# A change to a kernel

A Trainium2 kernel in Tile. Each change is traced through the code before it is run; then its result is given, and at the end why.

## The kernel

This version passes the check below. Parts that the changes do not touch are left out, as marked.

~~~python
import math
from contextlib import ExitStack
from types import SimpleNamespace
import numpy as np
import concourse.bass as bass
import concourse.tile as tile
from concourse import bass_isa, mybir
from concourse._compat import with_exitstack
from concourse.masks import make_identity
F32 = mybir.dt.float32
F32R = mybir.dt.float32r
BF16 = mybir.dt.bfloat16
FP8 = mybir.dt.float8e4
I32 = mybir.dt.int32
AF = mybir.ActivationFunctionType
ALU = mybir.AluOpType
AX = mybir.AxisListType
P = 128
NT = 16
NG = 4
GT = 4
GN = GT * P
UT = 2
UN = UT * P
S = 64
EPS = 1e-5
NEG = -1.0e30
ROUND = 12582912.0
DT = 0.1
COLS = [
# ... lines 31 to 40 left out
COL_AT = {}
for _name, _n in COLS:
    COL_AT[_name] = sum(n for _, n in COLS[: len(COL_AT)])
NCOL = sum(n for _, n in COLS)
SINGLE = ("L1_ffn_b_h2", "L1_ffn_shared_weight")
FOURFOLD = ("L1_ffn_b_r1", "L1_ffn_b_h1")
def col(K, name, i=0):
    at = COL_AT[name] + i
    return K.cols[:, at : at + 1]
BANKS = {"s": 2, "t": 2, "c1": 1, "c2": 1, "g": 1, "n": 1}
def bank(K, tag, shape, dt=F32):
    if tag == "c":
        K.cturn = not K.cturn
        tag = "c2" if K.cturn else "c1"
    if tag == "1":
        tag = "c1"
    if tag == "2":
        tag = "c2"
    return K.ps.tile(shape, dt, tag=tag, name=f"{tag}_ps", bufs=BANKS[tag])
class Task:
    def __init__(self, steps):
        self.steps = steps
    def step(self):
        return next(self.steps, StopIteration) is not StopIteration
    def finish(self):
        while self.step():
            pass
def interleave(K, units, depth=2, lag=1, rate=1):
# ... lines 69 to 84 left out
class Later:
    def __init__(self, K):
        self.__dict__.update(K=K, nc=self, vector=self)
    def __setattr__(self, name, value):
        setattr(self.K, name, value)
    def __getattr__(self, name):
        K = self.__dict__["K"]
        if hasattr(K, name):
            return getattr(K, name)
        if not hasattr(K.nc.vector, name) or name in ENGINES:
            return getattr(K.nc, name)
        def call(*args, **kwargs):
            step = getattr(K.nc.vector, name)(*args, **kwargs)
            in_turn(K, [K.mark, step])
            return step
        return call
ENGINES = ("vector", "scalar", "gpsimd", "tensor", "sync")
def ln_moments(K, pool, xg):
    nc = K.nc
    n = xg.shape[1]
    st = pool.tile([P, n, 6], F32, name="ln_st")
    mv = pool.tile([P, n, 2], F32, name="ln_mv")
    for t in range(n):
        nc.vector.bn_stats(st[:, t, :], xg[:, t, :])
        nc.vector.bn_aggr(mv[:, t, :], st[:, t, :])
    return mv
def rsqrt(K, pool, v, name):
    out = pool.tile(list(v.shape), F32, name=name)
    K.nc.gpsimd.tensor_tensor(out, v, K.neghalf.to_broadcast(list(v.shape)), ALU.pow)
    return out
def ln_stats(K, pool, xg):
    mv = ln_moments(K, pool, xg)
    rs = pool.tile([P, xg.shape[1]], F32, name="ln_rs")
    K.nc.vector.tensor_scalar(rs, mv[:, :, 1], EPS, None, ALU.add)
    return mv, rsqrt(K, pool, rs, "ln_rstd")
def ln_twice(K, pool, mv):
    rs = pool.tile([P, mv.shape[1]], F32, name="ln_rs2")
    K.nc.vector.tensor_scalar(rs, mv[:, :, 1], 1.0 + EPS, EPS * EPS, ALU.mult, ALU.add)
    return rsqrt(K, pool, rs, "ln_r2")
def ln_apply(K, out, xg, mv, rstd):
    for t in range(xg.shape[1]):
        step = K.nc.vector.tensor_scalar(
            out[:, t, :], xg[:, t, :], mv[:, t, 0:1], rstd[:, t : t + 1], ALU.subtract, ALU.mult
        )
    return step
def normed(K, pool, xg, name, tag=""):
    mv, rstd = ln_stats(K, pool, xg)
    xn = pool.tile(list(xg.shape), F32, name=name, tag=tag or name)
    K.normed = ln_apply(K, xn, xg, mv, rstd)
    return xn
def turned(K, src, tag, dt=F32):
    n = src.shape[1]
    ps = bank(K, tag, [P, n, P], dt)
    for t in range(n):
        K.nc.tensor.transpose(ps[:, t, :], src[:, t, :], K.identr if dt == F32R else K.ident)
    return ps.rearrange("p t k -> p (t k)")
def split(K, pool, src, name, engine=None, bufs=None, after=None):
    nc = K.nc
    hi = pool.tile(list(src.shape), F32R, name=f"{name}_hi", bufs=bufs)
    lo = pool.tile(list(src.shape), F32R, name=f"{name}_lo", bufs=bufs)
    first = nc.vector.tensor_copy(hi, src)
    if after:
        in_turn(K, [after, first])
    if not isinstance(K, Later):
        K.mark = first
    (engine or nc.gpsimd).tensor_tensor(lo, src, hi.bitcast(F32), ALU.subtract)
    return hi, lo
def load_split(K, pool, name, shape, src, tmp, tag, after=None, minus=None):
    raw = tmp.tile(shape, F32, name=f"{name}_raw", tag=tag)
    for part, place in src(raw) if callable(src) else ((raw, src),):
        K.nc.sync.dma_start(part, place)
    if minus is not None:
        K.nc.scalar.mul(raw[:, minus, :], raw[:, minus, :], -1.0)
    return split(K, pool, raw, name, after=after)
def mm3(K, ps, w, x, start, stop):
    for i, (a, b) in enumerate(((0, 0), (1, 0), (0, 1))):
        K.nc.tensor.matmul(ps, w[a], x[b], start=start and i == 0, stop=stop and i == 2)
def both(pair, fn):
    return fn(pair[0]), fn(pair[1])
def bias_row(K, pool, terms, name, tag="n"):
    nc = K.nc
    ps = bank(K, tag, [P, P])
    for i, (vec, mat) in enumerate(terms):
        nc.tensor.matmul(
            ps, vec.to_broadcast([P, P]), mat, start=(i == 0), stop=(i == len(terms) - 1)
        )
    row = pool.tile([P, P], F32, name=name)
    nc.vector.tensor_copy(row, ps)
    return row
def top2(K, pool, lg, below, name):
# ... lines 175 to 178 left out
    for i in range(2):
        m = pool.tile([P, n], F32, name=f"{name}_m{i}")
        nc.vector.tensor_reduce(m, lg, AX.X, ALU.max)
        s = pool.tile(full, F32, name=f"{name}_s{i}")
        nc.vector.tensor_tensor(s, lg, m.unsqueeze(2).to_broadcast(full), ALU.is_equal)
        nc.vector.tensor_tensor(s, s, K.rank.unsqueeze(1).to_broadcast(full), ALU.mult)
        ms = pool.tile([P, n], F32, name=f"{name}_ms{i}")
        nc.vector.tensor_reduce(ms, s, AX.X, ALU.max)
        hot = pool.tile(full, F32, name=f"{name}_hot{i}")
        nc.vector.tensor_tensor(hot, s, ms.unsqueeze(2).to_broadcast(full), ALU.is_equal)
        if i == 0:
            rest = pool.tile(full, F32, name=f"{name}_rest")
# ... lines 191 to 195 left out
def constants(K, pool):
    nc = K.nc
    K.ident = pool.tile([P, P], F32, name="ident")
    make_identity(nc, K.ident)
    K.neghalf = pool.tile([P, 1], F32, name="neghalf")
    nc.vector.memset(K.neghalf, -0.5)
def later_constants(K, pool):
    nc = K.nc
    K.identb = pool.tile([P, P], BF16, name="identb")
    nc.vector.tensor_copy(K.identb, K.ident)
    K.identr = pool.tile([P, P], F32R, name="identr")
    nc.vector.tensor_copy(K.identr, K.ident)
    K.half = pool.tile([P, NCOL], F32, name="half_cols")
    nc.vector.tensor_scalar(K.half, K.cols, 0.5, None, ALU.mult)
    K.pair_mask = pool.tile([P, GT, P], BF16, name="pair_mask")
# ... lines 211 to 213 left out
    K.rank = pool.tile([P, 8], F32, name="rank")
# ... lines 215 to 219 left out
def l0_products(K, out, left, right, hf):
    ps = [bank(K, tag, [P, 4, P]) for tag in ("s", "t")]
    for j in range(4):
        for r in range(2):
            rows = slice(r * S, (r + 1) * S)
            K.nc.tensor.matmul(ps[r][:, j, :], left[rows, 4 * hf + j, :], right[rows, 4 * hf + j, :], start=True, stop=True)
    for r in range(2):
        out(ps[r], hf, r)
def l0_xattn(K):
    nc, tc, ins = K.nc, K.tc, K.ins
    with (
        tc.tile_pool(name="l0x_w", bufs=1, reuse_waits="tile") as wp,
        tc.tile_pool(name="l0x_g", bufs=2, reuse_waits="tile") as gp,
        tc.tile_pool(name="l0x_t", bufs=L0_BUFS, reuse_waits="tile") as tp,
    ):
        C = SimpleNamespace(gp=gp, tp=tp, tok={}, keys={}, G={})
        C.A = tuple(wp.tile([P, 16, P], F32R, name=f"A_{n}") for n in ("hi", "lo"))
        C.N = wp.tile([P, 16, P], F32, name="N")
        with tc.tile_pool(name="first", bufs=1, side="right", reuse_waits="tile") as first:
            l0_load(K, C, 0)
            w = {n: first.tile([P, 8, P], F32, name=n) for n in ("WqT", "WkT", "WvT", "Wo")}
            from_dram = {n: ins[f"L0_xattn_{n}"].rearrange("(c p) d -> p c d", p=P) for n in w}
            half = [slice(4 * hf, 4 * hf + 4) for hf in range(2)]
            gains = wp.tile([P, 2, P], F32, name="gains")
# ... lines 244 to 252 left out
            def take_A(ps, hf, r):
                hi, lo = (heads(a, hf, r) for a in C.A)
                scale = 1.0 / math.sqrt(64.0)
                nc.scalar.activation(hi, ps, AF.Copy, scale=scale)
                nc.vector.scalar_tensor_tensor(lo, ps, scale, hi.bitcast(F32), ALU.mult, ALU.subtract)
# ... lines 258 to 268 left out
        K.cols = K.load(K.const, "cols", [P, NCOL], ins["cols"])
# ... lines 270 to 272 left out
def l0_load(K, C, q):
    tok = C.tok[q] = C.gp.tile([P, GT, P], F32, name="kv_tok")
    for rows, name, queue in ((slice(0, S), "ctx_1024", K.nc.sync), (slice(S, P), "x", K.nc.scalar)):
        batches = K.ins[name].rearrange("(b s) d -> s b d", s=S)
        queue.dma_start(tok[rows, :, :], batches[:, GT * q : GT * (q + 1), :])
def l0_inputs(K, C, q):
    nc, gp = K.nc, C.gp
    tok = C.tok[q]
    mv = ln_moments(K, gp, tok)
    rs = gp.tile([P, GT], F32, name="ln_rs")
# ... lines 283 to 289 left out
    kvT = gp.tile(full, F32, name="kvT", bufs=3)
    ps = bank(K, "1", full)
# ... lines 292 to 296 left out
    C.keys[q] = (kvT, latp, tokp)
def l0_project(K, C, q, n, tag="g"):
    nc = K.nc
    if n == 0:
        C.G[q] = C.gp.tile([P, 4, 16, S], F32, name="G")
    ps = bank(K, tag, [P, 2, 4, S])
    for i in range(2):
        mm3(K, ps[:, i, :, :], both(C.A, lambda a: a[:, 2 * n + i, :]), C.keys[q][1], True, True)
    nc.scalar.copy(C.G[q][:, :, 2 * n : 2 * n + 2, :], ps.rearrange("p h b s -> p b h s"))
def l0_unit(K, C, q, t, hf, b):
# ... lines 307 to 310 left out
    G = C.G[q]
# ... lines 312 to 315 left out
    if (hf, b) == (0, 0):
        C.Ct = C.gp.tile([P, 16, P], F32, name="Ct", bufs=1)
    Ct = C.Ct
    ps = bank(K, "s", [P, 4, P])
# ... lines 320 to 322 left out
    nm = tp.tile([P, 4], F32, name="nm")
    K.mark = nc.vector.tensor_reduce(nm, ps, AX.X, ALU.max, negate=True)
    e = tp.tile([P, 4, P], F32, name="e")
    rs = tp.tile([P, 4], F32, name="rs")
# ... lines 327 to 339 left out
    ps = bank(K, "t", [P, 4, P])
    for j in range(4):
        nc.tensor.transpose(ps[:, j, :], e[:, j, :], K.ident)
    hi = tp.tile([P, 4, P], F32R, name="pT_hi", bufs=2)
    lo = tp.tile([P, 4, P], F32R, name="pT_lo", bufs=2)
# ... lines 345 to 347 left out
    ps = bank(K, "1", [P, 8, S])
# ... lines 349 to 352 left out
        ps = bank(K, "g", [P, P])
# ... lines 354 to 359 left out
MOE_AT = 28
L0_RATE = 3
def mid_begin(K):
    nc, tc = K.nc, K.tc
    K.mid = ExitStack()
    wp = K.midw = K.mid.enter_context(tc.tile_pool(name="mid_w", bufs=1, side="right", reuse_waits="tile"))
    K.midp = K.mid.enter_context(tc.tile_pool(name="mid", bufs=1, side="right", reuse_waits="tile"))
    K.behind.append(Task(mid_weights(K, wp, K.midp)))
def mid_weights(K, wp, gp):
# ... lines 369 to 372 left out
    K.w1 = wp.tile([P, 512], F32R, name="w1")
# ... lines 374 to 376 left out
    K.w2 = wp.tile([P, 4, P], F32, name="w2")
    nc.vector.tensor_scalar(K.w2, q, -128.0, 0.25, ALU.add, ALU.mult)
    nc.gpsimd.tensor_tensor(K.w2, K.w2, s, ALU.mult)
    K.b2 = bias_row(K, wp, [(col(K, "L0_ffn_fc2_bias"), K.ident)], "b2")
    nc.vector.tensor_scalar(K.b2, K.b2, 0.5, None, ALU.mult)
    yield
    all3 = gp.tile([P, 3, P], F32, name="w3", tag="d")
# ... lines 384 to 386 left out
    K.Wo1 = K.load(wp, "Wo1", [P, P], K.ins["L1_xattn_Wo"])
    scale = 1.0 / math.sqrt(128.0)
    K.A1 = wp.tile([P, P], F32, name="A1")
    K.c1 = wp.tile([P, 1], F32, name="c1")
    ps = bank(K, "n", [P, 3, P])
# ... lines 392 to 395 left out
    K.N1 = wp.tile([P, P], F32, name="N1")
# ... lines 397 to 399 left out
    K.bo1 = bias_row(K, wp, [(col(K, "L1_xattn_bv"), K.Wo1), (col(K, "L1_xattn_bo"), K.ident)], "bo1")
    yield from range(MOE_AT)
    yield from l1_ffn_weights(Later(K), K.moe_3, gp)
def mid_group(K, g):
    nc, gp = K.nc, K.midp
    xg = K.x[g]
    full = [P, GT, P]
    def tile(tag, shape=full, dt=F32, bufs=None):
        return gp.tile(shape, dt, tag=tag, name=tag, bufs=bufs)
    ctx = tile("ctx")
    nc.sync.dma_start(ctx, K.tokens(K.ins["ctx_1024"], g))
    ps = turned(K, ctx, "n")
    K.ctxT[g] = K.const.tile([P, GN], F32, name=f"ctxT{g}")
# ... lines 413 to 418 left out
    ps = turned(K, h, "n")
    hT = tile("b", [P, GN])
    hi, lo = tile("c", [P, GN], F32R), tile("d", [P, GN], F32R)
    nc.scalar.activation(hi, ps, AF.Identity, bias=col(K, "L0_ffn_ln_beta"), scale=col(K, "L0_ffn_ln_gamma"))
    nc.vector.tensor_scalar(hT, ps, col(K, "L0_ffn_ln_gamma"), col(K, "L0_ffn_ln_beta"), ALU.mult, ALU.add)
    nc.gpsimd.tensor_tensor(lo, hT, hi.bitcast(F32), ALU.subtract)
    yield
    rs = gp.tile([P, GT], F32, name="ln_rs")
    nc.vector.tensor_scalar(rs, mv[:, :, 1], EPS, None, ALU.add)
    xn = tile("a")
    ln_apply(K, xn, xg, mv, rsqrt(K, gp, rs, "ln_rstd"))
    nc.gpsimd.tensor_tensor(xn, xn, K.b2.unsqueeze(1).to_broadcast(full), ALU.add)
    nc.gpsimd.tensor_tensor(xg, xg, xn, ALU.add)
    y = tile("y", [P, 4, GN])
    for c in range(4):
        ps = bank(K, W1_TAGS[c % len(W1_TAGS)], [P, GN])
        for i, part in enumerate((hi, lo)):
            nc.tensor.matmul(ps, K.w1[:, c * P : (c + 1) * P], part, start=(i == 0), stop=(i == 1))
        th = tile("ba"[c % 2], [P, GN])
        nc.scalar.activation(th, ps, AF.Tanh, bias=half_col(K, "L0_ffn_fc1_bias", c), scale=half_col(K, "L0_ffn_fc1_scales", c))
        nc.scalar.activation(y[:, c, :], ps, AF.Identity, bias=col(K, "L0_ffn_fc1_bias", c), scale=col(K, "L0_ffn_fc1_scales", c))
        nc.vector.scalar_tensor_tensor(y[:, c, :], th, 1.0, y[:, c, :], ALU.add, ALU.mult)
        yield
    ps = bank(K, "n", full)
# ... lines 443 to 448 left out
    ps = turned(K, qn, "n")
# ... lines 450 to 452 left out
    ps = bank(K, "n", [P, GN])
    nc.tensor.matmul(ps, K.A1, qT, start=True, stop=True)
    G = tile("c", [P, GN])
    nc.scalar.activation(G, ps, AF.Identity, bias=K.c1)
    nc.gpsimd.tensor_tensor(xg, xg, K.bo1.unsqueeze(1).to_broadcast(full), ALU.add)
    yield
    ps = bank(K, "n", full)
# ... lines 460 to 463 left out
    ps = bank(K, "n", full)
    nc.tensor.matmul(ps, K.identb, K.pair_mask, start=True, stop=False)
# ... lines 466 to 468 left out
    nm = gp.tile([P, GT], F32, name="m_nm")
    nc.vector.tensor_reduce(nm, ps, AX.X, ALU.max, negate=True)
    e = tile("d")
    rs = gp.tile([P, GT], F32, name="m_rs")
    for t in range(GT):
        nc.scalar.activation(e[:, t, :], ps[:, t, :], AF.Exp, bias=nm[:, t : t + 1], accum_out=rs[:, t : t + 1])
    nc.vector.reciprocal(rs, rs)
    yield
    ps = turned(K, e, "n")
# ... lines 478 to 480 left out
    ps = bank(K, "n", [P, GN])
# ... lines 482 to 484 left out
    CT = tile("c", [P, GN])
    nc.scalar.copy(CT, ps)
    yield
    ps = bank(K, "n", full)
# ... lines 489 to 495 left out
def l1_ffn_weights(K, pool, tmp):
    nc, ins = K.nc, K.ins
    K.rt = tmp.tile([P, GT, P], F32R, name="rt")
    nc.gpsimd.memset(K.rt.bitcast(F32), 0.0)
    nc.gpsimd.tensor_copy(K.rt, K.rt.bitcast(F32))
    K.w_r1 = K.load(K.moe_r, "w_r1", [P, 32], ins["L1_ffn_w_r1"])
    K.w_r2 = K.load(K.moe_r, "w_r2", [P, 32], ins["L1_ffn_w_r2"])
    K.w_h2 = K.load(pool, "w_h2", [P, 4], ins["L1_ffn_w_h2"])
    K.w_h1 = K.load(pool, "w_h1", [P, 32], ins["L1_ffn_w_h1"])
    K.sw = pool.tile([P, 1], F32, name="sw")
    nc.scalar.activation(K.sw, half_col(K, "L1_ffn_shared_weight"), AF.Tanh)
    nc.vector.tensor_scalar(K.sw, K.sw, 0.5, 0.5, ALU.mult, ALU.add)
    K.rw = pool.tile([P, 1], F32, name="rw")
    nc.vector.tensor_scalar(K.rw, K.sw, -0.5, 0.5, ALU.mult, ALU.add)
    at = COL_AT["L1_ffn_b_r2"]
    K.br2 = bias_row(K, K.moe_r, [(K.cols[:, at : at + 1], K.ident)], "br2")
    yield
    K.w1p = load_split(K, K.moe_1, "w1e", [P, 2, 512], K.chunks(ins["L1_ffn_expert_w1"]), tmp, "y", minus=1)
    yield
    halves = [slice(r * S, (r + 1) * S) for r in range(2)]
    K.ws1p = load_split(
        K, K.moe_1, "ws1", [P, 2, P], lambda raw: [(raw[:, :, half], K.chunks(ins["L1_ffn_w_s1"])) for half in halves],
        tmp, "b", minus=1,
    )
    K.ws2p = load_split(K, pool, "ws2", [P, 384], lambda raw: [(raw[half, :], ins["L1_ffn_w_s2"]) for half in halves], tmp, "c")
    at = COL_AT["L1_ffn_b_s1"]
    K.bs1 = pool.tile([P, 1], F32, name="bs1")
    for half in halves:
        nc.sync.dma_start(K.bs1[half, :], ins["cols"][0:S, at : at + 1])
    K.wf1 = K.load(pool, "wf1", [P, 256], ins["L1_ffn_w_f1"])
    yield
    hi = K.b2p = pool.tile([P, 2, 384], F32R, name="b2r_hi")
    nc.gpsimd.memset(hi.bitcast(F32), 0.0)
    nc.gpsimd.tensor_copy(hi, hi.bitcast(F32))
    raw = K.load(tmp, "a", [P, 384], ins["b2r"])
    for k, own in enumerate(halves):
        low = slice(64 * k + 32, 64 * k + 64)
        nc.vector.tensor_copy(hi[own, k, :], raw[own, :])
        nc.vector.tensor_tensor(hi[low, k, :], raw[low, :], hi[low, k, :].bitcast(F32), ALU.subtract)
    K.selp = K.moe_1.tile([P, 10, P], F32R, name="selp")
# ... lines 536 to 538 left out
    for i, tag in enumerate(("b", "c")):
        chunks = slice(i * 3, (i + 1) * 3)
        raw = K.load(tmp, tag, [P, 3, P], sel[:, chunks, :])
        n = 3 if i == 0 else 1
        for k, own in enumerate(halves):
            nc.vector.tensor_copy(K.selp[own, 4 * k + 3 * i : 4 * k + 3 * i + n, :], raw[own, :n, :])
    nc.vector.tensor_copy(K.selp[:, 8:10, :], raw[:, 1:3, :])
    yield
    row = bias_row(K, pool, [(col(K, "L1_ffn_integration_weight"), K.ident)], "iw")
    nc.vector.tensor_scalar(row, row, 0.5, None, ALU.mult)
    raw = K.load(tmp, "d", [P, 2, P], K.chunks(ins["L1_ffn_w_f2"]))
    K.wf2 = pool.tile([P, 2, P], F32, name="wf2")
    nc.gpsimd.tensor_tensor(K.wf2, raw, row.unsqueeze(1).to_broadcast([P, 2, P]), ALU.mult)
    yield
    K.bf2 = bias_row(K, pool, [(col(K, "L1_ffn_b_f2"), K.ident)], "bf2")
    nc.vector.tensor_tensor(K.bf2, K.bf2, row, ALU.mult)
    yield
    K.w2p = load_split(K, K.moe_2, "w2e", [P, 4, 384], K.chunks(ins["L1_ffn_expert_w2"]), tmp, "y")
EARLY_TAGS = "t"
ROUTER_TAGS = "22"
W1_TAGS = "n"
LATE_TAGS = "n"
HSPLIT = lambda nc: nc.scalar.copy
# ... lines 562 to 564 left out
PREP_AT = 12
EARLY_CTX = (0, 1)
# ... lines 567 to 569 left out
MH_BUFS = 2
MASK_BUFS = 4
T_BUFS = 2
G_BUFS = 3
W_LAST = 1
E_LATER = 0
E_TAGS = "nn"
HVM = 2
PAD1 = 48
PAD2 = 128
STEP_BUFS = 2
F1_BUFS = 2
CTX_TAGS = "tt"
def half_col(K, name, i=0):
    at = COL_AT[name] + i
    return K.half[:, at : at + 1]
def l1_ffn(K, ctx):
    nc, tc = K.nc, K.tc
    with ExitStack() as stack:
        mp = [stack.enter_context(tc.tile_pool(name=f"l1f_m{i}", bufs=1, reuse_waits="tile")) for i in range(MASK_BUFS)]
        C = SimpleNamespace(mp=mp)
        units = [Task(l1_ffn_unit(K, C, g, u)) for g in range(NG) for u in range(GT // UT)]
        tail = K.behind.pop()
        while K.behind:
# ... lines 594 to 597 left out
        with (
            tc.tile_pool(name="l1f_p", bufs=G_BUFS, reuse_waits="tile") as C.pp,
            tc.tile_pool(name="l1f_g", bufs=2, reuse_waits="tile") as C.gp,
            tc.tile_pool(name="l1f_t", bufs=T_BUFS, reuse_waits="tile") as C.ep,
            tc.tile_pool(name="l1f_hh", bufs=1, reuse_waits="tile") as C.hh,
            tc.tile_pool(name="l1f_mh", bufs=MH_BUFS, reuse_waits="tile") as C.mh,
            tc.tile_pool(name="l1f_h", bufs=2, reuse_waits="tile") as C.h,
            tc.tile_pool(name="l1f_ml", bufs=MH_BUFS, reuse_waits="tile") as C.ml,
# ... lines 606 to 611 left out
def l1_ffn_behind(K, ctx, tail):
# ... lines 613 to 616 left out
    prep = ctx.enter_context(K.tc.tile_pool(name="prep", bufs=1, side="right", reuse_waits="tile"))
    if PAD1: prep.tile([P, PAD1], F32, name="pad1")
# ... lines 619 to 623 left out
    early = ctx.enter_context(K.tc.tile_pool(name="early", bufs=1, side="right", reuse_waits="tile"))
    with K.tc.tile_pool(name="early_t", bufs=1, side="right", reuse_waits="tile") as tp:
        for g in EARLY_CTX:
            yield from heads_context(later if E_LATER else K, early, tp, g, E_TAGS)
    if W_LAST:
        yield from l2_ffn_weights(later, prep)
def l1_ffn_router(K, sp, g):
    nc = K.nc
    full = [P, GT, 8]
    tag = ROUTER_TAGS[g == NG - 1]
    xn = normed(K, sp, K.x[g], "xn")
    ps = turned(K, xn, tag)
    xT = K.route.tile([P, GN], F32, name=f"xT{g}")
    nc.scalar.copy(xT, ps)
    yield
    K.xT[g] = xT
    nc.gpsimd.tensor_tensor(K.x[g], K.x[g], xn, ALU.add)
    ps = bank(K, tag, [P, P])
    for t in range(GT):
        nc.tensor.matmul(ps[32 * t : 32 * t + 32, :], K.w_r1, xT[:, t * P : (t + 1) * P], start=True, stop=True)
    hr = sp.tile([P, P], F32, name="hr")
    nc.scalar.activation(hr, ps, AF.Gelu, bias=col(K, "L1_ffn_b_r1"))
    yield
    ps = bank(K, tag, full)
    nc.tensor.matmul(ps, hr, K.w_r2, start=True, stop=True)
    lg = sp.tile(full, F32, name="lg")
    nc.vector.tensor_tensor(lg, ps, K.br2[:, 0:8].unsqueeze(1).to_broadcast(full), ALU.add)
    hots, (m1, m2) = top2(K, sp, lg, NEG, "rt")
    nc.vector.tensor_tensor(m1, m1, m2, ALU.subtract)
    nc.scalar.activation(m1, m1, AF.Tanh, scale=0.5)
    nc.vector.tensor_scalar(m2, m1, -1.0, 1.0, ALU.mult, ALU.add)
    nc.vector.tensor_scalar(m1, m1, 1.0, None, ALU.add)
# ... lines 656 to 664 left out
    ps = turned(K, rt, tag, F32R)
    rT = K.route.tile([P, GN], F32R, name=f"rT{g}")
    nc.vector.tensor_copy(rT, ps)
    K.rT[g] = rT
def l1_ffn_unit(K, C, g, u):
    nc = K.nc
    tags = EARLY_TAGS if g * (GT // UT) + u < MASK_BUFS else LATE_TAGS
    turn = iter(range(5))
    tok = slice(u * UN, (u + 1) * UN)
    xT = K.xT[g][:, tok]
    rT = K.rT[g][:, tok]
    slot = MASK_BUFS - 1 - (g * (GT // UT) + u) % MASK_BUFS
    mask = C.mp[slot].tile([P, 4, 2, UN], FP8, name="mask")
    cw = C.mp[slot].tile([P, 2, UN], F32, name="cw")
    for c in range(4):
        ps = bank(K, tags[next(turn) % len(tags)], [P, 2, UN])
        for k in range(2):
            nc.tensor.matmul(ps[:, k, :], K.selp[:, 4 * k + c, :], rT, start=True, stop=True)
        nc.scalar.activation(mask[:, c, :, :], ps, AF.Copy, saturate=False)
    ps = bank(K, tags[next(turn) % len(tags)], [P, 2, UN])
    for k in range(2):
        nc.tensor.matmul(ps[:, k, :], K.selp[:, 8 + k, :], rT, start=True, stop=True)
    nc.scalar.copy(cw, ps)
    yield
    gp, ep = C.gp, C.ep
    xg = K.x[g][:, u * UT : (u + 1) * UT, :]
    xp = split(K, C.pp, xT, "xp")
    vT = vp = None
    for it in range(2):
        parts = [xp] if it == 0 else [xp, vp]
        hs = gp.tile([P, UN], F32R, name="hs")
        mh = []
        for c in range(0, 4, 2):
            ps = bank(K, "s", [P, 2, UN])
            for i in range(2):
                for k, part in enumerate(parts):
                    w1 = both(K.w1p, lambda w: w[:, k, (c + i) * P : (c + i + 1) * P])
                    mm3(K, ps[:, i, :], w1, part, k == 0, k == len(parts) - 1)
            h = C.h.tile([P, 2, UN], F32, name="h")
            for i in range(2):
                nc.scalar.activation(h[:, i, :], ps[:, i, :], AF.Gelu, bias=col(K, "L1_ffn_expert_b1", c + i))
            full = [P, 2, 2, UN]
            m = C.hh.tile(full, F32, name="m")
            hi, lo = C.mh.tile(full, F32R, name="mh_hi"), C.ml.tile(full, F32R, name="mh_lo")
            nc.vector.tensor_tensor(m, h.unsqueeze(2).to_broadcast(full), mask[:, c : c + 2, :, :], ALU.mult)
            HSPLIT(nc)(hi, m)
            nc.vector.tensor_tensor(lo, m, hi.bitcast(F32), ALU.subtract)
            mh.append((hi, lo))
        ps = bank(K, "s", [P, UN])
        for k, part in enumerate(parts):
            mm3(K, ps, both(K.ws1p, lambda w: w[:, k, :]), part, k == 0, k == len(parts) - 1)
        nc.scalar.activation(hs, ps, AF.Gelu, bias=K.bs1)
        nc.scalar.activation(ps[S:P, :], ps[S:P, :], AF.Gelu, bias=K.bs1[S:P, :])
        nc.vector.tensor_tensor(hs[S:P, :], ps[S:P, :], hs[S:P, :].bitcast(F32), ALU.subtract)
        if Y1:
            yield
        tg = ep.tile([P, 3, UN], F32, name="tg", bufs=T_BUFS)
        be = ep.tile([P, 3, UN], F32, name="be", bufs=T_BUFS)
        ta = ep.tile([P, 3, UN], F32, name="ta", bufs=T_BUFS) if it else None
        def slots(o):
            ps = bank(K, "c", [P, 2, UN])
            cols = slice(o * P, (o + 1) * P)
            for n, (hi, lo) in enumerate(mh):
                for part, x in ((0, hi), (1, hi), (0, lo)):
                    for i in range(2):
                        first, last = (n, i) == (0, 0) and part == 0 and x is hi, (n, i) == (1, 1) and x is lo
                        nc.tensor.matmul(ps, K.w2p[part][:, 2 * n + i, cols], x[:, i, :, :], start=first, stop=last)
                        if first:
                            for k in range(2):
                                nc.tensor.matmul(ps[:, k, :], K.b2p[:, k, cols], rT, start=False, stop=False)
            return ps
        def shared(ps, o):
            for i in range(2):
                nc.tensor.matmul(ps, K.ws2p[i][:, o * P : (o + 1) * P], hs, start=(i == 0), stop=(i == 1))
        def tanh(out, ps, own, o):
            nc.scalar.activation(out[:, 1:3, :], ps, AF.Tanh, scale=0.5)
            nc.scalar.activation(out[:, 0, :], own, AF.Tanh, bias=half_col(K, "L1_ffn_b_s2", o), scale=0.5)
        own = bank(K, "g", [P, 2, UN])
        for i in range(2):
            shared(own[:, i, :], 1 + i)
        ps = slots(1)
        step = [nc.scalar.activation(be[:, 1:3, :], ps, AF.Softplus)]
        with K.tc.high_priority():
            step.append(nc.scalar.activation(be[:, 0, :], own[:, 0, :], AF.Softplus, bias=col(K, "L1_ffn_b_s2", 1)))
            back = gp.tile([1, 1], F32, name="back")
            step.append(nc.scalar.activation(back, K.sw[0:1, :], AF.Gelu))
        in_turn(K, step)
        if it == 0:
            nc.vector.tensor_scalar(be[:, 0, :], be[:, 0, :], K.sw, None, ALU.mult)
            nc.vector.tensor_tensor(be[:, 1:3, :], be[:, 1:3, :], cw, ALU.mult)
        tanh(tg, slots(2), own[:, 1, :], 2)
        if it:
            nc.vector.tensor_scalar(tg[:, 0, :], tg[:, 0, :], 1.0, K.sw, ALU.add, ALU.mult)
            nc.vector.scalar_tensor_tensor(tg[:, 1:3, :], tg[:, 1:3, :], 1.0, cw, ALU.add, ALU.mult)
            own = bank(K, "g", [P, UN])
            shared(own, 0)
            tanh(ta, slots(0), own, 0)
        if Y2:
            yield
        step = gp.tile([P, UN], F32, name="step", bufs=STEP_BUFS)
        xnext = gp.tile([P, UN], F32, name="xnext")
        mu = col(K, "L1_ffn_mu")
        def total(t, engine=nc.vector):
            for j in (1, 2):
                engine.tensor_tensor(t[:, 0, :], t[:, 0, :], t[:, j, :], ALU.add)
            return t[:, 0, :]
        if it == 0:
            nc.vector.scalar_tensor_tensor(tg, tg, 1.0, be, ALU.add, ALU.mult)
            s2 = total(tg)
            nc.vector.scalar_tensor_tensor(step, xT, mu, s2, ALU.subtract, ALU.mult)
            nc.vector.scalar_tensor_tensor(xnext, step, -0.5 * DT, xT, ALU.mult, ALU.add)
            s1 = total(be, nc.gpsimd)
            vT = gp.tile([P, UN], F32, name="vT", bufs=G_BUFS)
            nc.vector.scalar_tensor_tensor(vT, xT, mu, s1, ALU.subtract, ALU.mult)
            vp = split(K, C.pp, vT, "vp")
        else:
            nc.vector.tensor_tensor(be, be, tg, ALU.mult)
            s2 = total(be)
            nc.vector.scalar_tensor_tensor(step, xT, mu, s2, ALU.subtract, ALU.mult)
            nc.vector.scalar_tensor_tensor(xnext, step, -0.5 * DT, xT, ALU.mult, ALU.add)
            nc.vector.scalar_tensor_tensor(ta, ta, 1.0, tg, ALU.add, ALU.mult)
            s1 = total(ta)
            nc.vector.tensor_tensor(step, s1, vT, ALU.mult)
            nc.vector.scalar_tensor_tensor(xnext, step, -0.25 * DT, xnext, ALU.mult, ALU.add)
        if Y3:
            yield
        ps = bank(K, "t", [UT * 32, P])
        for t in range(UT):
            nc.tensor.matmul(ps[32 * t : 32 * t + 32, :], K.w_h1, xnext[:, t * P : (t + 1) * P], start=True, stop=True)
        ht = gp.tile([UT * 32, P], F32, name="ht")
        nc.scalar.activation(ht, ps, AF.Gelu, bias=col(K, "L1_ffn_b_h1")[: UT * 32, :])
        ps = bank(K, "t", [P, UT])
        nc.tensor.matmul(ps, ht, K.w_h2[: UT * 32, :UT], start=True, stop=True)
        halt = gp.tile([P, UT], F32, name="halt")
        nc.scalar.activation(halt, ps, AF.Tanh, bias=half_col(K, "L1_ffn_b_h2"), scale=0.5)
        nc.vector.tensor_scalar(halt, halt, 1.0, None, ALU.add)
        ps = bank(K, "t", [P, 2, UN])
        f1 = gp.tile([P, 2, UN], F32, name="f1", bufs=F1_BUFS)
        for c in range(2):
            nc.tensor.matmul(ps[:, c, :], K.wf1[:, c * P : (c + 1) * P], xnext, start=True, stop=True)
        for c in range(2):
            nc.scalar.activation(f1[:, c, :], ps[:, c, :], AF.Gelu, bias=col(K, "L1_ffn_b_f1", c))
        ps = bank(K, "t", [P, UT, P])
        for t in range(UT):
            for c in range(2):
                nc.tensor.matmul(ps[:, t, :], f1[:, c, t * P : (t + 1) * P], K.wf2[:, c, :], start=(c == 0), stop=(c == 1))
        ref = gp.tile([P, UT, P], F32, name="ref")
        nc.vector.tensor_tensor(ref, ps, K.bf2.unsqueeze(1).to_broadcast([P, UT, P]), ALU.add)
        if it:
            for t in range(UT):
                nc.vector.scalar_tensor_tensor(
                    xg[:, t, :], ref[:, t, :], halt[:, t : t + 1], xg[:, t, :], ALU.mult, ALU.add
                )
            return
        for t in range(UT):
            nc.vector.tensor_scalar(ref[:, t, :], ref[:, t, :], halt[:, t : t + 1], None, ALU.mult)
        nc.gpsimd.tensor_tensor(xg, xg, ref, ALU.add)
        ps = bank(K, "t", [P, UN])
        for t in range(UT):
            nc.tensor.transpose(ps[:, t * P : (t + 1) * P], ref[:, t, :], K.ident)
        xiT = gp.tile([P, UN], F32, name="xiT", bufs=G_BUFS)
        nc.vector.tensor_tensor(xiT, ps, xT, ALU.add)
        xT = xiT
        xp = split(K, C.pp, xT, "xp", nc.vector)
        yield
DEPTH = (3, 3)
HX_LAG = 1
HX_RATE = 3
HX_BUFS = 3
KP = (2, 2)
EP = (3, 3)
PP = (3, 3)
KB_BUFS = 2
SCORES = ("ss", "ss")
TURN = "cc"
AV = ("g", "g")
QN = "nn"
FFN_TAGS = "t"
L3_RATE = 2
FFN_TURN = "g"
AHEAD = (2, 2)
LAST_ENDS = ((2, 4), (2, 4))
LAST_TAGS = "scgt"
HEAD_BLOCKS = ("L2", "L3")
def heads_constants(K, pool):
    nc = K.nc
    masks = []
    for name in ("causal", "outside"):
        t = pool.tile([P, S], F32, name=name)
# ... lines 854 to 867 left out
    K.masks = []
    for t, name in zip(masks, ("causal8", "outside8")):
        m = pool.tile([P, 8, S], BF16, name=name)
        nc.vector.tensor_copy(m, t.unsqueeze(1).to_broadcast([P, 8, S]))
        K.masks.append(m)
    K.head = pool.tile([P, 8], F32, name="head")
# ... lines 874 to 884 left out
    K.parity = pool.tile([P, P], F32, name="parity")
# ... lines 886 to 889 left out
def heads_weights(K, pool):
    nc = K.nc
    heads_constants(K, pool)
    yield
    w = [{n: K.load(pool, f"{b}_{n}", [P, P], K.ins[f"{b}_xattn_{n}"]) for n in ("Wq", "Wk", "Wv", "Wo")} for b in HEAD_BLOCKS]
    K.hw = w
    twice = [w[i]["Wk"].rearrange("p (n f) -> p n f", n=2).unsqueeze(2).to_broadcast([P, 2, 2, S]) for i in range(2)]
    K.wkp = [pool.tile([P, 2, 2, S], F32, name=f"wk{i}") for i in range(2)]
    for i in range(2):
        nc.gpsimd.tensor_copy(K.wkp[i], twice[i])
    K.wvp = [pool.tile([P, 2, P], F32R, name=f"wv_{n}") for n in ("hi", "lo")]
# ... lines 901 to 904 left out
    K.hbo = [
        bias_row(K, pool, [(col(K, f"{b}_xattn_bv"), w[i]["Wo"]), (col(K, f"{b}_xattn_bo"), K.ident)], f"hbo{i}")
        for i, b in enumerate(HEAD_BLOCKS)
    ]
    yield
    K.hbq = pool.tile([P, 2, 2], F32, name="hbq")
    for i, b in enumerate(HEAD_BLOCKS):
        at = COL_AT[f"{b}_bq2"]
        nc.vector.tensor_scalar(K.hbq[:, i, :], K.cols[:, at : at + 2], 1.0 / math.sqrt(8.0), None, ALU.mult)
def heads_room(K, pool):
    K.hq = [pool.tile([P, 2, GT, 2, S], F32, name=f"hq{i}") for i in range(2)]
    for t in K.hq:
        K.nc.gpsimd.memset(t, 0.0)
def heads_keys(K, pool, i, g, tags):
    nc = K.nc
    kT = pool.tile([P, 2, GT, S], F32, name=f"hk{i}{g}")
    for half in range(2):
        ps = bank(K, tags[half], [P, GT, 2, S])
# ... lines 923 to 934 left out
    K.hk[i][g] = kT
def heads_context(K, pool, tp, g, tags):
    nc = K.nc
    hv = K.hv[g] = pool.tile([P, 2 * GT, 2, 8, 2, 9], F32, name=f"hv{g}")
# ... lines 939 to 944 left out
    for b in range(0, 2 * GT, 2):
        if b % GT == 0:
            full = [P, GT, 2, S]
            ctx = K.ctxT[g].rearrange("p (b s) -> p b s", s=S)[:, b : b + GT, :].unsqueeze(2).to_broadcast(full)
            hi = tp.tile(full, F32R, name="ctx_hi", bufs=1)
            lo = tp.tile(full, F32R, name="ctx_lo", bufs=1)
            nc.scalar.copy(hi, ctx)
            nc.vector.tensor_tensor(lo, ctx, hi.bitcast(F32), ALU.subtract)
        ps = bank(K, tags[0], [P, 2, 2, P])
# ... lines 954 to 963 left out
def heads_pools(K, stack, i, side):
    b = HEAD_BLOCKS[i]
    return SimpleNamespace(**{
        n: stack.enter_context(K.tc.tile_pool(name=f"{b}_{n}", bufs=bufs, side=at, reuse_waits="tile"))
        for n, bufs, at in (("op", 2, "left"), ("gp", 2, "left"), ("ep", EP[i], side), ("pp", PP[i], side))
    }, kp=K.kp)
def heads_xattn(K, i, after, pools):
    C = SimpleNamespace(i=i, w=K.hw[i], after=after, **vars(pools))
    C.inputs = [Task(heads_inputs(K, C, g)) for g in range(NG)]
    interleave(K, (Task(heads_tile(K, C, g, t)) for g in range(NG) for t in range(GT)), DEPTH[i], HX_LAG, L3_RATE if i else HX_RATE)
def heads_inputs(K, C, g):
    nc, gp, w = K.nc, C.gp, C.w
# ... lines 976 to 979 left out
        K.l3_first = K.normed
    if C.i == 0 and g not in EARLY_CTX:
        yield from heads_context(K, K.late_v, gp, g, CTX_TAGS)
    ps = turned(K, qn, QN[C.i])
    qnT = gp.tile([P, GT, 2, S], F32, name="hqnT")
    nc.scalar.copy(qnT, ps.rearrange("p (t b s) -> p t b s", b=2, s=S))
    yield
    ps = bank(K, QN[C.i], [P, 2, GT, S])
# ... lines 988 to 992 left out
    scale = 1.0 / math.sqrt(8.0)
    for half in range(2):
        bias = K.hbq[:, C.i, half : half + 1]
        nc.vector.tensor_scalar(hq[0:S, half, :, 0, :], ps[0:S, half, :, :], scale, bias[0:S, :], ALU.mult, ALU.add)
        nc.scalar.activation(hq[S:P, half, :, 1, :], ps[S:P, half, :, :], AF.Identity, bias=bias[S:P, :], scale=scale)
def heads_tile(K, C, g, t):
    nc, tp = K.nc, C.op
    if t == 0:
        C.inputs[g].finish()
        C.o = C.op.tile([P, GT, P], F32, name="ho")
# ... lines 1003 to 1005 left out
    kb = C.kp.tile([P, 2, 8, S], F32, name="kb")
# ... lines 1007 to 1014 left out
    nm = tp.tile([P, 16], F32, name="nm", bufs=HX_BUFS)
    e = C.ep.tile([P, 16, S], F32, name="e")
    for half in range(2):
        ps = bank(K, SCORES[C.i][half], [P, 8, S])
        heads = slice(half * 8, half * 8 + 8)
        nc.tensor.matmul(ps, K.identb, K.masks[C.i], start=True, stop=False)
# ... lines 1021 to 1025 left out
    pT = C.pp.tile([P, 8, P], F32, name="hpT")
    for n in range(2):
        ps = bank(K, TURN[C.i], [P, 4, P])
# ... lines 1029 to 1042 left out
    rs = tp.tile([P, 16], F32, name="rs", bufs=HX_BUFS)
# ... lines 1044 to 1054 left out
    tiles = slice(t + 1 - n, t + 1)
    xg = K.x[g][:, tiles, :]
    ps = turned(K, o[:, tiles, :], QN[C.i])
    oT = C.op.tile([P, GN], F32, name="hoT")[:, : n * P]
# ... lines 1059 to 1061 left out
    ps = bank(K, QN[C.i], [P, n, P])
    for t in range(n):
        K.l2_last = nc.tensor.matmul(ps[:, t, :], oT[:, t * P : (t + 1) * P], C.w["Wo"], start=True, stop=True)
    nc.vector.tensor_tensor(xg, ps, xg, ALU.add)
    C.after(g, tiles)
def scales(K, pool, amax, n, top, name):
    nc = K.nc
    nc.vector.tensor_scalar(amax, amax, 1e-8, None, ALU.max)
    sc = pool.tile([P, n], F32, name=f"{name}_sc")
    nc.vector.reciprocal(sc, amax)
    nc.vector.tensor_scalar(sc, sc, float(top), None, ALU.mult)
    inv = pool.tile([P, n], F32, name=f"{name}_inv")
    nc.vector.reciprocal(inv, sc)
    return sc, inv
def global_amax(K, pool, per_group, name):
    nc = K.nc
    one = pool.tile([P, 1], F32, name=f"{name}_one")
    nc.vector.tensor_reduce(one, per_group, AX.X, ALU.max)
    out = pool.tile([P, 1], F32, name=f"{name}_all")
    step = nc.gpsimd.partition_all_reduce(out, one, P, bass_isa.ReduceOp.max)
    return out, step
def codes(K, chunks, scale):
    nc = K.nc
    steps = []
    for i in range(0, len(chunks), 2):
        pair = chunks[i : i + 2]
        if scale is None:
            steps += [nc.vector.tensor_scalar(x, x, ROUND, ROUND, ALU.add, ALU.subtract) for x in pair]
        else:
            steps += [nc.vector.tensor_scalar(x, x, scale, ROUND, ALU.mult, ALU.add) for x in pair]
            steps += [nc.vector.tensor_scalar(x, x, ROUND, None, ALU.subtract) for x in pair]
    return steps
def load_table(K, pool, func, src):
    out = pool.tile([1, 1], F32, name="table")
    K.nc.scalar.activation(out, src[0:1, 0:1], func)
def in_turn(K, steps):
    for a, b in zip(steps, steps[1:]):
        order = mybir.DependencyInfo(mybir.DependencyClass.NoSync, mybir.DependencyReason.DATA)
        K.tc.add_manual_dep(b.ins, a.ins.name, order, reason="order of issue")
def l2_ffn_weights(K, wp):
# ... lines 1102 to 1104 left out
    for t, name in ((W_inT, "wi"), (W_out, "wo")):
        yield
        amax = wp.tile([P, 4], F32, name=f"{name}_amax")
# ... lines 1108 to 1116 left out
    K.w_in = wp.tile([P, 512], BF16, name="w_in")
    nc.vector.tensor_copy(K.w_in, turned(K, W_inT, "n"))
    K.l2bo = bias_row(K, wp, [(col(K, "L2_ffn_b_out"), K.ident)], "l2_bo")
def l2_ffn_inputs(K, g, tiles):
    nc, gp = K.nc, K.l2xp
    if tiles.start == 0:
        K.l2x[g] = gp.tile([P, GT, P], F32, name=f"l2_xn{g}")
    xg, xn = K.x[g][:, tiles, :], K.l2x[g][:, tiles, :]
    ln_apply(K, xn, xg, *ln_stats(K, gp, xg))
    at = 2 * g + tiles.start // 2
    nc.vector.tensor_reduce(K.l2am[:, at : at + 1], xn, AX.XY, ALU.max, apply_absolute_value=True)
L2_SCALAR = (2, 3)
KEY_TAGS = "tn"
KEY_DVE = ()
KEYS_FIRST = 2
CODES_LATE = (2, 3)
W3_AT = 2
ODD_ACT = 1
AM_SPLIT = 1
OUT_TILES = 2
def l2_ffn_hidden(K, gp):
    nc, wp = K.nc, K.l2p
    amax, K.amax_step = global_amax(K, wp, K.l2am, "x")
    for xg in K.x:
# ... lines 1141 to 1144 left out
    both_inv = wp.tile([P, 4], F32, name="both_inv")
    nc.vector.tensor_scalar(both_inv, K.wi_inv, inv, None, ALU.mult)
    am = wp.tile([P, 4 * NG], F32, name="h_am")
    nc.vector.memset(am, 0.0)
    K.l2h = []
    steps = codes(K, [K.l2x[g] for g in range(NG)], sc)
    in_turn(K, steps)
    K.l2codes = steps[0]
    for g in range(NG):
        xn = K.l2x[g]
        ps = turned(K, xn, "t")
        hi = gp.tile([P, GN], BF16, name="xq_hi")
        lo = gp.tile([P, GN], BF16, name="xq_lo")
        nc.scalar.copy(hi, ps)
        nc.vector.tensor_tensor(lo, ps, hi, ALU.subtract)
        h = wp.tile([P, 4, GN], F32, name=f"l2_h{g}", tag=f"l2_h{g}")
# ... lines 1161 to 1170 left out
    sc, K.l2inv = scales(K, wp, amax, 1, 32767, "h")
# ... lines 1172 to 1174 left out
        K.l2h[g] = tiles = [h[:, :, t * P : (t + 1) * P] for t in range(GT)]
# ... lines 1176 to 1192 left out
        K.l3_first = steps[-1]
    ps = bank(K, tag, [P, GT, P])
# ... lines 1195 to 1198 left out
        tiles = slice(t, t + OUT_TILES)
        nc.vector.scalar_tensor_tensor(K.x[g][:, tiles, :], ps[:, tiles, :], K.l2inv, K.x[g][:, tiles, :], ALU.mult, ALU.add)
    yield
def l3_ffn_weights(K, pool, tmp):
    parts = []
    for name, n, src in (("gate", 8, "L3_ffn_gate_w"), ("W3", 1024, "L3_ffn_weight")):
        hi, lo = (pool.tile([P, n], F32R, name=f"{name}_{part}") for part in ("hi", "lo"))
        raw = tmp.tile([P, n], F32, name=f"{name}_raw")
        K.nc.sync.dma_start(raw, K.ins[src])
        in_turn(K, [K.normed, K.nc.vector.tensor_copy(hi, raw)])
        K.nc.gpsimd.tensor_tensor(lo, raw, hi.bitcast(F32), ALU.subtract)
        parts.append((hi, lo))
    K.gate, K.W3 = parts
def l3_ffn(K, gp, tp, g, tiles, tags):
# ... lines 1213 to 1215 left out
    xg = K.x[g][:, tiles, :]
    mv, rstd = ln_stats(K, gp, xg)
    xn = gp.tile([P, GT, P], F32, name="l3_xn")[:, :n, :]
    ln_apply(K, xn, xg, mv, rstd)
    ps = turned(K, xn, FFN_TURN)
    xT = tuple(gp.tile([P, GN], F32R, name=f"l3_xT_{part}")[:, : n * P] for part in ("hi", "lo"))
# ... lines 1222 to 1224 left out
    ps = bank(K, FFN_TURN, full)
# ... lines 1226 to 1228 left out
    lg = gp.tile([P, GT, 8], F32, name="l3_lgs")[:, :n, :]
    nc.vector.tensor_copy(lg, ps)
    (hot1, hot2), (m1, m2) = top2(K, gp, lg, NEG, "l3t")
    e2 = gp.tile([P, n], F32, name="l3_e2")
    nc.vector.tensor_tensor(e2, m2, m1, ALU.subtract)
    nc.scalar.activation(e2, e2, AF.Exp)
    den = gp.tile([P, n], F32, name="l3_den")
# ... lines 1236 to 1241 left out
    for t in range(n):
        x = xg[:, t, :]
        y = tp.tile([P, 8, P], F32, name="l3_y")
# ... lines 1245 to 1261 left out
def fused_kernel(ctx: ExitStack, tc: tile.TileContext, ins: dict, out: bass.AP):
    nc = tc.nc
    K = SimpleNamespace(nc=nc, tc=tc, ins=ins, out=out, behind=[], beside=[], cturn=0)
    const = K.const = ctx.enter_context(tc.tile_pool(name="const", bufs=1))
    K.ps = ctx.enter_context(tc.tile_pool(name="ps", bufs=1, space=bass.MemoryType.PSUM))
    def load(pool, name, shape, src, dt=F32, queue=None):
        t = pool.tile(shape, dt, name=name, tag=name)
        (queue or nc.sync).dma_start(t, src)
        return t
    K.load = load
    K.chunks = lambda ap: ap.rearrange("(c p) n -> p c n", p=P)
    K.tokens = lambda ap, g: ap[g * GN : (g + 1) * GN, :].rearrange("(t p) d -> p t d", p=P)
    K.x = [None] * NG
    K.ctxT = [None] * NG
    K.hv = [None] * NG
    K.hk = [[None] * NG, [None] * NG]
    K.moe_stack = ExitStack()
    K.route, K.moe_1, K.moe_2, K.moe_3, K.moe_r = (
        K.moe_stack.enter_context(tc.tile_pool(name=n, bufs=1, reuse_waits="tile")) for n in ("route", "moe_1", "moe_2", "moe_3", "moe_r")
    )
    K.xT, K.rT = {}, {}
# ... lines 1283 to 1286 left out
    with ExitStack() as inner:
        late, late_k, K.late_v, x_pool = (
            inner.enter_context(tc.tile_pool(name=n, bufs=1, reuse_waits="tile")) for n in ("late", "late_k", "late_v", "l2_x")
        )
        heads_room(K, late)
        K.l2x = {}
        K.l2xp = x_pool
        if PAD2: x_pool.tile([P, PAD2], F32, name="pad2")
        K.l2am = x_pool.tile([P, 2 * NG], F32, name="x_am")
        nc.gpsimd.memset(K.l2am, 0.0)
        K.kp = ctx.enter_context(tc.tile_pool(name="kp", bufs=KB_BUFS, side="right", reuse_waits="tile"))
        wp = ctx.enter_context(tc.tile_pool(name="l3f_w", bufs=1, side="right", reuse_waits="tile"))
        with ExitStack() as stack:
            l2_pools = heads_pools(K, stack, 0, "right")
            K.l3w = wp, stack.enter_context(tc.tile_pool(name="l3f_raw", bufs=1, reuse_waits="tile"))
            heads_xattn(K, 0, lambda g, tiles: l2_ffn_inputs(K, g, tiles), l2_pools)
        l2_stack = ExitStack()
        K.l2p = l2_stack.enter_context(tc.tile_pool(name="l2f_w", bufs=1, side="right", reuse_waits="tile"))
        head_pools = heads_pools(K, inner, 1, "left")
        with tc.tile_pool(name="l2f", bufs=2, reuse_waits="tile") as gp:
# ... lines 1307 to 1315 left out
        def after(g, tiles):
            if not ffn:
                for task in K.behind:
                    task.finish()
                l2_stack.close()
                for n in ("l3f", "l3f_t"):
                    ffn.append(ctx.enter_context(tc.tile_pool(name=n, bufs=2, side="right", reuse_waits="tile")))
            K.behind.append(Task(l3_ffn(K, *ffn, g, tiles, LAST_TAGS if tiles.stop == GT and g == NG - 1 else FFN_TAGS)))
# ... lines 1324 to 1326 left out
def _arranged(inputs):
    a = {k: np.asarray(v) for k, v in inputs.items()}
    for block in ("L2", "L3"):
        for n in ("bq", "bk"):
            a[f"{block}_{n}2"] = np.tile(a[f"{block}_xattn_{n}"].reshape(2, 1, S), (1, 2, 1))
    rows = []
    for name, n in COLS:
# ... lines 1334 to 1336 left out
        if name in FOURFOLD:
            v = np.tile(v, 4)
# ... lines 1339 to 1379 left out
def kernel(**inputs):
# ... lines 1381 to 1384 left out
    ins = {
        k[3:]: nc.dram_tensor(k, v.shape, mybir.dt.from_np(v.dtype), kind="ExternalInput").ap()
        for k, v in arrays.items()
    }
    out = nc.dram_tensor("out", (NT * P, P), F32, kind="ExternalOutput").ap()
# ... lines 1390 to 1394 left out
~~~

## The check

Each version is built for the chip and then run in the instruction-level simulator with its race detector on. The run must end, and the outputs must be finite and agree with the reference within bounds. A version can fail by a data race, a semaphore race, a deadlock, NaN or inf, wrong values, a read of memory that it has not written, or a refusal by the build. The simulator fills memory that was never written with NaN and refuses most reads of bytes that still belong to an earlier tile. Tile gives a tile its slot at its first write; tiles of one tag take their slots in the order in which the code first writes them, while other ready work may be reordered; a deadlock over slots is found when the kernel is built. The race detector takes semaphore waits and drains, with what follows from them, as order. Queue order serves between TensorE's matmuls and transposes, except in the row-tile case below; on another engine it does not order a compute instruction's write after an earlier compute instruction's read, whatever the distance. It also counts as data races, when nothing orders them, two engines on one PSUM bank and 32-partition quadrant, reads included; two matmuls from different row tiles of one tiling mode into one bank and quadrant; and two Pool instructions in which different Q7 cores both read or both write the same 16 partitions, the cores being counted from each operand's start partition. A wait on an engine's compute instruction covers its earlier compute instructions. Most reads of SBUF or PSUM bytes last written under another tensor's name are refused, padding included.

## Change 1, to the kernel above

~~~diff
--- before.py
+++ after.py
@@ -501,7 +501,9 @@
     K.w_r1 = K.load(K.moe_r, "w_r1", [P, 32], ins["L1_ffn_w_r1"])
     K.w_r2 = K.load(K.moe_r, "w_r2", [P, 32], ins["L1_ffn_w_r2"])
     K.w_h2 = K.load(pool, "w_h2", [P, 4], ins["L1_ffn_w_h2"])
-    K.w_h1 = K.load(pool, "w_h1", [P, 32], ins["L1_ffn_w_h1"])
+    K.w_h1 = pool.tile([P, P], F32, name="w_h1")
+    for i in range(4):
+        nc.sync.dma_start(K.w_h1[:, 32 * i : 32 * i + 32], ins["L1_ffn_w_h1"])
     K.sw = pool.tile([P, 1], F32, name="sw")
     nc.scalar.activation(K.sw, half_col(K, "L1_ffn_shared_weight"), AF.Tanh)
     nc.vector.tensor_scalar(K.sw, K.sw, 0.5, 0.5, ALU.mult, ALU.add)
@@ -550,9 +552,8 @@
     K.wf2 = pool.tile([P, 2, P], F32, name="wf2")
     nc.gpsimd.tensor_tensor(K.wf2, raw, row.unsqueeze(1).to_broadcast([P, 2, P]), ALU.mult)
     yield
-    K.bf2 = bias_row(K, pool, [(col(K, "L1_ffn_b_f2"), K.ident)], "bf2")
-    nc.vector.tensor_tensor(K.bf2, K.bf2, row, ALU.mult)
-    yield
+    K.bf2 = pool.tile([P, 1], F32, name="bf2")
+    nc.vector.tensor_tensor(K.bf2, col(K, "L1_ffn_b_f2"), half_col(K, "L1_ffn_integration_weight"), ALU.mult)
     K.w2p = load_split(K, K.moe_2, "w2e", [P, 4, 384], K.chunks(ins["L1_ffn_expert_w2"]), tmp, "y")
 EARLY_TAGS = "t"
 ROUTER_TAGS = "22"
@@ -637,7 +638,6 @@
     nc.scalar.copy(xT, ps)
     yield
     K.xT[g] = xT
-    nc.gpsimd.tensor_tensor(K.x[g], K.x[g], xn, ALU.add)
     ps = bank(K, tag, [P, P])
     for t in range(GT):
         nc.tensor.matmul(ps[32 * t : 32 * t + 32, :], K.w_r1, xT[:, t * P : (t + 1) * P], start=True, stop=True)
@@ -788,45 +788,35 @@
             nc.vector.scalar_tensor_tensor(xnext, step, -0.25 * DT, xnext, ALU.mult, ALU.add)
         if Y3:
             yield
-        ps = bank(K, "t", [UT * 32, P])
-        for t in range(UT):
-            nc.tensor.matmul(ps[32 * t : 32 * t + 32, :], K.w_h1, xnext[:, t * P : (t + 1) * P], start=True, stop=True)
-        ht = gp.tile([UT * 32, P], F32, name="ht")
-        nc.scalar.activation(ht, ps, AF.Gelu, bias=col(K, "L1_ffn_b_h1")[: UT * 32, :])
-        ps = bank(K, "t", [P, UT])
-        nc.tensor.matmul(ps, ht, K.w_h2[: UT * 32, :UT], start=True, stop=True)
-        halt = gp.tile([P, UT], F32, name="halt")
-        nc.scalar.activation(halt, ps, AF.Tanh, bias=half_col(K, "L1_ffn_b_h2"), scale=0.5)
-        nc.vector.tensor_scalar(halt, halt, 1.0, None, ALU.add)
+        ps = bank(K, "t", [P, UN])
+        nc.tensor.matmul(ps, K.w_h1, xnext, start=True, stop=True)
+        ht = gp.tile([P, UN], F32, name="ht")
+        nc.scalar.activation(ht, ps, AF.Gelu, bias=col(K, "L1_ffn_b_h1"))
         ps = bank(K, "t", [P, 2, UN])
         f1 = gp.tile([P, 2, UN], F32, name="f1", bufs=F1_BUFS)
         for c in range(2):
             nc.tensor.matmul(ps[:, c, :], K.wf1[:, c * P : (c + 1) * P], xnext, start=True, stop=True)
         for c in range(2):
             nc.scalar.activation(f1[:, c, :], ps[:, c, :], AF.Gelu, bias=col(K, "L1_ffn_b_f1", c))
-        ps = bank(K, "t", [P, UT, P])
-        for t in range(UT):
-            for c in range(2):
-                nc.tensor.matmul(ps[:, t, :], f1[:, c, t * P : (t + 1) * P], K.wf2[:, c, :], start=(c == 0), stop=(c == 1))
-        ref = gp.tile([P, UT, P], F32, name="ref")
-        nc.vector.tensor_tensor(ref, ps, K.bf2.unsqueeze(1).to_broadcast([P, UT, P]), ALU.add)
-        if it:
-            for t in range(UT):
-                nc.vector.scalar_tensor_tensor(
-                    xg[:, t, :], ref[:, t, :], halt[:, t : t + 1], xg[:, t, :], ALU.mult, ALU.add
-                )
-            return
-        for t in range(UT):
-            nc.vector.tensor_scalar(ref[:, t, :], ref[:, t, :], halt[:, t : t + 1], None, ALU.mult)
-        nc.gpsimd.tensor_tensor(xg, xg, ref, ALU.add)
         ps = bank(K, "t", [P, UN])
-        for t in range(UT):
-            nc.tensor.transpose(ps[:, t * P : (t + 1) * P], ref[:, t, :], K.ident)
-        xiT = gp.tile([P, UN], F32, name="xiT", bufs=G_BUFS)
-        nc.vector.tensor_tensor(xiT, ps, xT, ALU.add)
-        xT = xiT
-        xp = split(K, C.pp, xT, "xp", nc.vector)
-        yield
+        nc.tensor.matmul(ps, K.w_h2[:, 0:1].to_broadcast([P, P]), ht, start=True, stop=True)
+        halt = gp.tile([P, UN], F32, name="halt")
+        nc.scalar.activation(halt, ps, AF.Tanh, bias=half_col(K, "L1_ffn_b_h2"), scale=0.5)
+        nc.vector.tensor_scalar(halt, halt, 1.0, None, ALU.add)
+        ps = bank(K, "t", [P, UN])
+        for c in range(2):
+            nc.tensor.matmul(ps, K.wf2[:, c, :], f1[:, c, :], start=(c == 0), stop=(c == 1))
+        xiT = gp.tile([P, UN], F32, name="xoT") if it else gp.tile([P, UN], F32, name="xiT", bufs=G_BUFS)
+        nc.vector.scalar_tensor_tensor(xiT, ps, K.bf2, halt, ALU.add, ALU.mult)
+        nc.vector.tensor_tensor(xiT, xiT, xT, ALU.add)
+        if it == 0:
+            xT = xiT
+            xp = split(K, C.pp, xT, "xp", nc.vector)
+            yield
+    ps = bank(K, "t", [P, UT, P])
+    for t in range(UT):
+        nc.tensor.transpose(ps[:, t, :], xiT[:, t * P : (t + 1) * P], K.ident)
+    nc.vector.tensor_tensor(xg, ps, xg, ALU.add)
 DEPTH = (3, 3)
 HX_LAG = 1
 HX_RATE = 3
~~~

### Trace

1. The hunks in order. (a) `K.w_h1` becomes a `[P, P]` tile in `pool` (moe_3), filled by four sync DMAs of 32 columns. (b) `K.bf2` becomes `[P, 1]`, one vector multiply. Its bias_row, with a bank of tag "n", goes, and so does one `yield`. (c) The router loses the gpsimd add of `xn` into `K.x[g]`. (d) The end of `l1_ffn_unit` stays feature-major: ht and halt are `[P, UN]`, ref is gone, xiT is formed directly, a new "xoT" tag appears in gp, and each unit ends with transposes and one add into xg.

2. The w_h1 load. For i = 0, 1, 2, 3 the DMAs write columns 0:32, 32:64, 64:96 and 96:128, so all 128 columns of all 128 partitions are written. The source has the shape `[P, 32]`, as the removed load used it. The destinations do not overlap, so the DMAs need no order among themselves. The reader is `nc.tensor.matmul(ps, K.w_h1, xnext, ...)`, which reads the tile under its own name, and Tile derives its waits on all four writes. In `Later`, `nc.sync` falls to `name in ENGINES` and gives the real queue. `K.w_h1 = ...` goes through `__setattr__` to the real K. The load is sound.

3. What does the halt layer compute? Output row 32i+j is hidden unit j for i = 0..3, with 256 columns of tokens. Its bias `col(K, "L1_ffn_b_h1")` is in FOURFOLD, which tiles the 32 values four times, so row 32i+j gets bias j. ht is correct and all 128 rows are written.

4. Next, `K.w_h2[:, 0:1].to_broadcast([P, P])` as stationary operand gives out[m, n] = sum over k of w_h2[k, 0] * ht[k, n], the same in every row m. This is right only if column 0 is zero outside rows 0..31. The old code used `K.w_h2[: UT * 32, :UT]` against an ht whose rows 0..31 belonged to token tile 0 and rows 32..63 to tile 1. For that to separate the tiles, column 0 must be zero in rows 32..63. Rows 64..127 are set in the left-out lines of `_arranged`. The `[P, 4]` shape with four groups of 32 fits a block diagonal, but the printed lines do not prove it. No printed line contradicts it. A step-0 stationary operand is already the form that `bias_row` uses.

5. The halt scalar: `half_col(K, "L1_ffn_b_h2")` is in SINGLE, one value carried on the partitions. It formerly served 128 token partitions and now serves 128 feature partitions. tanh(0.5 z + 0.5 b) + 1 is the same value as before, now laid out `[feature, token]`.

6. The wf2 product: `matmul(ps, K.wf2[:, c, :], f1[:, c, :])` has stationary [128 hidden, 128 d] and moving [128 hidden, 256 tokens], so the output is [d, token], summed over c = 0 and 1. The start flag is on c = 0 only, and the output is 1 KiB in one bank, with no other open group in it. wf2 already carries 0.5 * integration_weight per d along its free axis. The bias was b_f2[d] * 0.5 * iw[d] in a row. Now it is `col(b_f2) * half_col(integration_weight)`, the same product per partition d. `K.half` covers all NCOL columns, so that column exists.

7. Does `nc.vector.tensor_tensor` work for bf2 in `Later`? `nc` and `vector` are both the Later object. `tensor_tensor` is not a name on K, so `call` runs the real instruction and adds an edge from K.mark to it. Both are VectorE instructions and the mark is older, so the edge alone makes no cycle. The old tensor_tensor took the same edge. bf2's four bytes per partition are all written.

8. The yield removed before `w2e` moves that load one step earlier. It takes tmp tag "y", shared with mid_group's `y`. In whichever code order they fall, the second tile waits for the release of the first. The pending readers of `y` are PE matmuls that do not depend on w2p. The hi copy's edge is only behind K.mark. The stepping loop for K.behind is partly left out, but a generator ending one step sooner is handled by `next(..., StopIteration)`. No wait on this step count is printed.

9. The residual. Formerly x became x + xn + ref0*halt0 + ref1*halt1. Now it 0 gives xiT = (ps + bf2) * halt + xT, with xT = xn transposed from the router. It 1 gives xoT = (ps + bf2) * halt + xiT. The final transposes give xn + both terms, and `tensor_tensor(xg, ps, xg, ALU.add)` adds x. Is xn counted once? Its gpsimd add is gone from the router and it enters through xT only, so the count is one. The slices 0:128 and 128:256 of xoT land in tiles t = 0 and 1 of the `[P, UT, P]` bank, matching xg's two tiles.

10. Which waits leave with the removed blocks? The gpsimd writes to K.x[g] are gone. The router's read of K.x[g] in `normed` comes before, and the final vector write waits where Tile tracks it. xn's remaining reader is the transpose in `turned`. Nothing printed between router and unit end needs x to include xn.

11. Operand rules: `scalar_tensor_tensor(xiT, ps, K.bf2, halt, ...)` has one PSUM tensor, one SBUF tensor and an SBUF pointer scalar, all from partition 0. The Trainium skill's PSUM page allows VectorE one PSUM tensor input, and this keeps to one. The following `tensor_tensor(xiT, xiT, xT)` has two SBUF inputs both starting in quadrant 0. The in-place dependency gets Tile's wait. The fp32 transposes write PSUM in fp32.

12. PSUM turns: tag "t" has two slots. Within a tail, the firsts are h1, f1, h2, wf2, transposes. The third write (h2) waits for the h1 bank, released by the ht Gelu, which needs only that bank. The fourth waits for f1's two Gelus, which need only matmuls already issued. The transposes wait for h2's bank, read by the halt Tanh. None of these releases depends on the newer tile. The old column-tile writes into one bank are gone.

13. Slots in gp: xiT has three, written at the end of it 0 and now read at the end of it 1 instead of only up to xnext. vT also has three, written a segment part earlier and read until just before Y3. Even if Y3 yields, xiT's span shifts with its later start, so it holds no more units at once than vT does. xoT has two slots and dies within the segment that writes it. No slot cycle shows.

14. Space: gp with bufs=2 gains 512 bytes for ht, about 992 for halt and 1024 for xoT, and loses 1024 for ref, about 1.5 KiB per slot and 3 KiB in all. w_h1 adds 384 and bf2 gives back about 480. Pools elsewhere (prep, early, the router's pool) have sizes in left-out lines, so the total cannot be formed. The pools are many and large, so this is the main remaining exposure.

15. Weighing: no fault is certain or followed to a failure. The riskiest new access is the column-0 broadcast of w_h2 over 128 rows, supported by the old block use of `[:64, :2]` and the fourfold layout, though not closed by a printed line. The other is 3 KiB more in l1f_g. The algebra, layouts, written bytes and slots all close, so the forecast is that the version passes, with a refusal for space as the next likeliest outcome.

Verdict before the run: it passes the check (chance of passing: 77 in 100).

### Result

The version passed the check. It also gave the right result on a Trainium2 chip.

## Why change 1 passed

A near version deadlocked:

~~~text
DeadlockException: Deadlock detected!
Tile ctx_hi_6723 (needed by I-6725, InstTensorCopy from kernel.py::941) is waiting for a slot of tag 'ctx_hi' (without tag= or offset=, a tile's tag is its name) of pool 'early_t' (bufs=1); all of that tag's slots are held by ctx_hi_6545.
Tile xiT_5149 (needed by I-5150, InstTensorScalarPtr from kernel.py::810) is waiting for a slot of tag 'xiT' (without tag= or offset=, a tile's tag is its name) of pool 'l1f_g' (bufs=3); all of that tag's slots are held by xiT_4516, xiT_4721, xiT_4941.
Tile n_ps_5846 (needed by I-5847, InstMatmult from kernel.py::682) is waiting for a slot of tag 'n' of pool 'ps' (bufs=1); all of that tag's slots are held by n_ps_5842.
[cut]
~~~

From that version to this one:

~~~diff
--- before.py
+++ after.py
@@ -807,5 +807,5 @@
         for c in range(2):
             nc.tensor.matmul(ps, K.wf2[:, c, :], f1[:, c, :], start=(c == 0), stop=(c == 1))
-        xiT = gp.tile([P, UN], F32, name="xiT", bufs=G_BUFS)
+        xiT = gp.tile([P, UN], F32, name="xoT") if it else gp.tile([P, UN], F32, name="xiT", bufs=G_BUFS)
         nc.vector.scalar_tensor_tensor(xiT, ps, K.bf2, halt, ALU.add, ALU.mult)
         nc.vector.tensor_tensor(xiT, xiT, xT, ALU.add)
~~~

The easiest break was the slot count of tag "xiT". The first-pass `xiT` becomes `xT` and is read in the second pass by `nc.vector.tensor_tensor(xiT, xiT, xT, ALU.add)`, so its slot stays held until that add.

In the near version the second pass also drew its result from tag "xiT" with `bufs=G_BUFS`, which is 3. The message shows `xiT_5149` waiting while `xiT_4516`, `xiT_4721` and `xiT_4941` hold all three slots. Its instruction `I-5150` is the `scalar_tensor_tensor` that writes xiT. Likely the holders are first-pass tiles of three units in flight and `xiT_5149` is the first-pass tile of a fourth. The number of units in flight is set in left-out lines. The waits on `ctx_hi` and `n` are likely consequences.

The line `name="xoT"` for `it` gives the second-pass tile its own tag, with the two slots of `l1f_g`. That write needs no "xiT" slot, the add runs, and the first-pass tile is released. The transposes that follow in the same segment release xoT. The rule, from the message and the code: a tile cannot take its slot while every slot of its tag is held by tiles whose release depends on it. The version also gave the right result on a chip.

The trace in hindsight. Step 13 decided it: it saw that xiT now lives to the end of the second pass and that xoT "dies within the segment that writes it". It did not ask what a shared tag would do, and it compared with vT rather than counting units, which rests on the left-out `interleave`. Step 15 names the w_h2 broadcast and space as riskiest and omits this tag.

Step 8 is false in "pending readers of `y` are PE matmuls": the printed `scalar_tensor_tensor(y[:, c, :], th, 1.0, y[:, c, :], ...)` reads y on VectorE too.

Step 14 recounts correctly: 512 + 992 + 1024 - 1024 = 1504 bytes per slot, 3008 for two. The pass settles its space doubt, and, with the chip result, step 4's doubt about w_h2 rows left out in `_arranged`.

To carry over. When a change makes one loop pass's tile live until the next pass's result is written, check whether both draw on one tag, and count the units in flight against its slots; a separate tag for the last result removes the self-wait.
